# A change to a kernel

A Trainium2 kernel in raw Bass. Each change is traced through the code before it is run; then its result is given, and at the end why.

## The inputs

From the reference program:

~~~python
kernel_name = 'mk_xattn_ffn_d1_seqx_r8_b5b2c8'
~~~

The reference program's inputs, by name, type and shape:

~~~text
x: float32 [8, 128, 512]
ctx_4096: float32 [8, 128, 512]
pos_BxS2: int32 [8, 128]
mask_BxSxS2_ik0: int32 [8, 128, 128]
L0_xattn_Wq: float32 [512, 4096]
L0_xattn_Wk: float32 [512, 1024]
L0_xattn_Wv: float32 [512, 1024]
L0_xattn_Wo: float32 [4096, 512]
L0_ffn_router_weight: float32 [64, 512]
L0_ffn_router_bias: float32 [64]
L0_ffn_expert_bias: float32 [64, 512]
~~~

## The kernel

This version passes the check below. Parts that the changes do not touch are left out, as marked.

~~~python
from contextlib import ExitStack
import numpy as np
import concourse.bass as bass
from concourse import mybir
F32 = mybir.dt.float32
F32R = mybir.dt.float32r
BF16 = mybir.dt.bfloat16
I32 = mybir.dt.int32
ALU = mybir.AluOpType
ACT = mybir.ActivationFunctionType
X_AXIS = mybir.AxisListType.X
B, S, E = 8, 128, 512
KV, GH, D = 8, 4, 128
NX, TOP = 64, 8
MAX_POS, THETA = 512, 10000.0
EPS = 1e-5
SCALE = float(D) ** -0.5
MASKED = -(2.0**100)
P = 128
W = 512
C = E // P
T = B * S
HALF = D // 2
HB = W // S
NH = T // W
KB = KV // GH
STEPS = KV * B
QT = KV * NH * GH
AHEAD = 7
FIRST = 2
U_CTX = 0
U_TAB = U_CTX + B
U_K = U_TAB + 2 * NH
U_V = U_K + KV * NH
U_Q = U_V + KB * B
X_AFTER = 5
RA, RB = 2, 4
A_Q = KV
B_O = KB * C
FF = 4
WK = 4
def xattn_ffn(nc, x, ctx, pos, mask, rope, wq, wk, wv, wo, router, router_bias, expert_bias, out):
    with ExitStack() as stack:
        kib = 1024
        base = -(-nc.sbuf_base // 32) * 32
        def at(name, cols, dt, offset, parts=P):
            return nc.alloc_sbuf_tensor_at(name, [parts] + cols, dt, offset=base + int(offset * kib))
        def bank(name):
            return stack.enter_context(nc.psum_tensor(name, [P, W], F32))
        def sem(name):
            return stack.enter_context(nc.semaphore(name))
        xT_hi = at("xT_hi", [C, T], F32R, 0)
        xT_lo = at("xT_lo", [C, T], F32R, 16)
        resid = at("resid", [B, E], F32, 32)
        cosT = at("cosT", [T], F32, 48)
        sinT = at("sinT", [T], F32, 52)
        mask_bias = at("mask_bias", [B, S], BF16, 56)
        kT = at("kT", [KV, T], F32, 58)
        values = at("values", [B, KV * D], F32, 90)
        table = at("table", [B, 2 * D], F32, 90)
        mask_in = at("mask_in", [B, S], I32, 98)
        router_in = at("router_in", [E], F32, 106, NX)
        ctx_in = at("ctx_in", [B, E], F32, 74)
# ... lines 64 to 71 left out
        wv_hi = [at("wv0_hi", [C, W], F32R, 122), at("wv1_hi", [C, W], F32R, 138)]
        wv_lo = [at("wv0_lo", [C, W], F32R, 130), at("wv1_lo", [C, W], F32R, 146)]
        wq_hi = at("wq_hi", [GH, C, D], F32R, 122)
        wq_lo = at("wq_lo", [GH, C, D], F32R, 130)
        wk_hi = at("wk_hi", [WK, C, D], F32R, 138)
        wk_lo = at("wk_lo", [WK, C, D], F32R, 146)
        qT = at("qT", [2, GH, W], F32, 138)
        ctxT_hi = at("ctxT_hi", [C, T], F32R, 154)
        ctxT_lo = at("ctxT_lo", [C, T], F32R, 170)
# ... lines 81 to 89 left out
        ring_a = at("ring_a", [RA, W], F32, 186)
# ... lines 91 to 93 left out
        ident = at("ident", [P], F32, 202)
        routerT = at("routerT", [C, NX], F32, 202.5)
        ebias = at("ebias", [E], F32, 203.5, NX)
        ones = at("ones", [P], F32, 206.75, 1)
        rbias = at("rbias", [NX], F32, 205.5, 1)
# ... lines 99 to 102 left out
        x_stats = at("x_stats", [B, 6], F32, 206)
        x_mv = at("x_mv", [B, 2], F32, 206.1875)
        x_var = at("x_var", [B], F32, 206.25)
        x_rstd = at("x_rstd", [B], F32, 206.28125)
        power = at("power", [B], F32, 206.3125)
        negmax = at("negmax", [2, GH], F32, 206.34375)
        sums = at("sums", [2, GH], F32, 206.375)
        rsum = at("rsum", [2, GH], F32, 206.40625)
        ff_stats = at("ff_stats", [6], F32, 206.4375)
        ff_mv = at("ff_mv", [2], F32, 206.46875)
        ff_var = at("ff_var", [1], F32, 206.5)
        ff_rstd = at("ff_rstd", [1], F32, 206.53125)
        ff_negmax = at("ff_negmax", [1], F32, 206.5625)
        ff_sum = at("ff_sum", [1], F32, 206.59375)
        ff_rsum = at("ff_rsum", [1], F32, 206.625)
        ff_top = at("ff_top", [TOP], F32, 206.65625)
        ff_wsum = at("ff_wsum", [2], F32, 206.6875)
        assert base + int(207.25 * kib) <= nc.sbuf_usable_end
        proj = [bank("proj0"), bank("proj1")]
        score = [bank("score0"), bank("score1")]
        probT = bank("probT")
        attnT = bank("attnT")
        outp = [bank("outp0"), bank("outp1")]
        x_bank = [probT, attnT]
        dma_a = [sem(f"dma_a{i}") for i in range(RA)]
        dma_b = [sem(f"dma_b{i}") for i in range(RB)]
        dma_x = [sem(f"dma_x{i}") for i in range(NH)]
        dma_ctx = [sem(f"dma_ctx{i}") for i in range(B // 2)]
        dma_pos = sem("dma_pos")
        dma_mask = sem("dma_mask")
# ... lines 133 to 137 left out
        ones_done = sem("ones_done")
        power_done = sem("power_done")
        pos_wrapped = sem("pos_wrapped")
        pos_summed = sem("pos_summed")
        pos_done = sem("pos_done")
        x_counted = sem("x_counted")
        x_averaged = sem("x_averaged")
        var_done = sem("var_done")
        rstd_done = sem("rstd_done")
        norm_done = sem("norm_done")
        router_ps = sem("router_ps")
        router_done = sem("router_done")
        proj_done = sem("proj_done")
        ctx_hi = sem("ctx_hi")
        x_ps = sem("x_ps")
        x_hi = sem("x_hi")
        x_lo = sem("x_lo")
        proj_free = sem("proj_free")
        rot_done = sem("rot_done")
        sin_done = sem("sin_done")
        rope_done = sem("rope_done")
        a_hi = sem("a_hi")
        a_lo = sem("a_lo")
        b_hi = sem("b_hi")
        b_lo = sem("b_lo")
# ... lines 163 to 196 left out
        f_mix = sem("f_mix")
        f_scaled = sem("f_scaled")
        f_added = sem("f_added")
        f_out = sem("f_out")
        block = stack.enter_context(nc.Block())
        def wait_ring(eng, sems, r, ring):
            r0, g, per = r if isinstance(r, tuple) else (r, 0, 0)
            eng.wait_ge(sems[r0 % ring], 16 * (r0 // ring + 1) + g * (16 * per // ring))
        def heads(tile):
            return tile.rearrange("p (h k) -> p h k", h=GH)
        def chunks(tile):
            return tile.rearrange("p (c k) -> p c k", c=C)
        @block.sync
        def _(sp):
            def load_wo(g, h):
                sp.wait_ge(b_lo, B_O - RB + h + 1 + g * GH)
                sp.dma_start(ring_b[:, h, :], wo[bass.ds(g * (GH * D) + h * D, D), :]).then_inc(dma_b[h % RB], 16)
            def load_wq(g, h):
                sp.wait_ge(a_lo, A_Q - RA + h + 1 + g * GH)
                sp.dma_start(ring_a[:, h % RA, :], wq[bass.ds(g * (GH * P) + h * P, P), :]).then_inc(dma_a[h % RA], 16)
            def load_wv(i):
                half, c = i // C, i % C
                sp.dma_start(ring_b[:, i % RB, :], wv[c * P:(c + 1) * P, half * W:(half + 1) * W]).then_inc(dma_b[i % RB], 16)
            for i in range(B // 2):
                sp.dma_start(ctx_in[:, 2 * i:2 * i + 2, :], ctx[2 * i:2 * i + 2].rearrange("b s e -> s b e")).then_inc(dma_ctx[i], 16)
                if i < RA:
                    sp.dma_start(ring_a[:, i, :], wk[i]).then_inc(dma_a[i], 16)
            for r in range(RA, KV):
                sp.wait_ge(a_lo, r - RA + 1)
                sp.dma_start(ring_a[:, r % RA, :], wk[r]).then_inc(dma_a[r % RA], 16)
                if r == RA:
                    for half in range(NH):
                        rows = slice(half * HB, (half + 1) * HB)
                        sp.dma_start(resid[:, rows, :], x[rows].rearrange("b s e -> s b e")).then_inc(dma_x[half], 16)
                    for i in range(RB):
                        load_wv(i)
            for i in range(RB, KB * C):
                sp.wait_ge(b_lo, i - RB + 1)
                load_wv(i)
            load_wq(0, 0)
            load_wq(0, 1)
            for h in range(GH):
                load_wo(0, h)
            load_wq(0, 2)
            load_wq(0, 3)
            load_wq(1, 0)
            load_wq(1, 1)
            def stream(g):
                for h in range(GH):
                    load_wo(g + 1, h)
                load_wq(g + 1, 2)
                load_wq(g + 1, 3)
            with sp.Fori(0, KV - 2) as g:
                stream(g)
                load_wq(g + 2, 0)
                load_wq(g + 2, 1)
            stream(KV - 2)
            for b in range(B):
                sp.wait_ge(f_out, b + 1)
                sp.dma_start(out[b], ff_out[:, b % 2, :]).then_inc(dma_out[b % 2], 16)
            for stored in dma_out:
                sp.wait_ge(stored, 16 * B // 2)
        @block.gpsimd
        def _(pool):
            def rotate(k, half):
                k0, g, per = k
                pool.wait_ge(rot_done, k0 + 1 + g * per)
                pool.tensor_tensor(rot[:, k0 % 2, :], rot[:, k0 % 2, :], sinT[:, half * W:(half + 1) * W],
                                   ALU.mult).then_inc(sin_done, 1)
            def lo_a(dst, hi, slot, count):
                pool.wait_ge(a_hi, count)
                pool.tensor_tensor(dst, chunks(ring_a[:, slot, :]), hi.bitcast(F32), ALU.subtract).then_inc(a_lo, 1)
            def lo_b(dst, hi, slot, count):
                pool.wait_ge(b_hi, count)
                pool.tensor_tensor(dst, ring_b[:, slot, :], hi.bitcast(F32), ALU.subtract).then_inc(b_lo, 1)
            pool.memset(ident[:, :], 0.0).then_inc(ident_done, 1)
            pool.memset(power[:, :], -0.5).then_inc(power_done, 1)
            pool.memset(ones[:, :], 1.0).then_inc(ones_done, 1)
            pool.wait_ge(ident_done, 1)
            pool.affine_select(out=ident[:, :], in_=ident[:, :], compare_op=ALU.not_equal, fill=1.0, base=0,
                               pattern=[[-1, P]], channel_multiplier=1).then_inc(ident_done, 1)
            pool.wait_ge(pos_done, 1)
            for b in range(B):
                pool.indirect_dma_start(table[:, b, :], None, rope,
                                        bass.IndirectOffsetOnAxis(ap=pos_idx[:, b:b + 1], axis=0),
                                        bounds_check=MAX_POS - 1).then_inc(dma_table[b], 16)
            for g in range(2):
                lo_a(wk_lo[:, g % WK], wk_hi[:, g % WK], g % RA, g + 1)
            for g in range(KV):
                for half in range(NH):
                    if g == 0 and half == 0:
                        pool.wait_ge(proj_free, U_TAB + 2 * NH)
                    rotate((g * NH + half, 0, 0), half)
                if g + 2 < KV:
                    lo_a(wk_lo[:, (g + 2) % WK], wk_hi[:, (g + 2) % WK], g % RA, g + 3)
                if 3 <= g < 3 + C:
                    i = g - 3
                    lo_b(wv_lo[0][:, i, :], wv_hi[0][:, i, :], i % RB, i + 1)
            pool.wait_ge(power_done, 1)
            pool.wait_ge(var_done, 1)
            pool.tensor_tensor(x_rstd[:, :], x_var[:, :], power[:, :], ALU.pow).then_inc(rstd_done, 1)
            for i in range(C, 2 * C):
                lo_b(wv_lo[1][:, i - C, :], wv_hi[1][:, i - C, :], i % RB, i + 1)
            for h in range(GH):
                lo_a(wq_lo[:, h], wq_hi[:, h], h % RA, A_Q + h + 1)
            def soften(p, count):
                pool.wait_ge(rsum_done, count)
                pool.tensor_tensor(probs[:, p], probs[:, p], rsum[:, p, :].unsqueeze(2).broadcast_to([P, GH, S]),
                                   ALU.mult).then_inc(soft_done, 1)
            def lo_v(g, b, first):
                n = b + g * B
                pool.wait_ge(vhi_done, n + 1)
                if not (first and b < 2):
                    pool.wait_ge(pv_done, n - 1)
                pool.tensor_tensor(v_lo[:, b % 2, :], values[:, b, bass.ds(g * D, D)], v_hi[:, b % 2, :].bitcast(F32),
                                   ALU.subtract).then_inc(vlo_done, 1)
            for j in range(AHEAD):
                rotate((KV * NH + j, 0, 0), j // GH % NH)
# ... lines 315 to 337 left out
            def ffn(b):
                if b >= 3:
                    ffn_add(b - 3)
                if 1 <= b < B + 1:
                    ffn_rstd(b - 1)
            def ffn_rstd(b):
                pool.wait_ge(f_var, b + 1)
                if b >= 1:
                    pool.wait_ge(f_x, b)
                pool.tensor_tensor(ff_rstd[:, :], ff_var[:, :], power[:, 0:1], ALU.pow).then_inc(f_rstd, 1)
            def ffn_add(b):
                pool.wait_ge(f_scaled, b + 1)
                pool.tensor_tensor(resid[:, b, :], ff_x[:, b % FF, :], resid[:, b, :], ALU.add).then_inc(f_added, 1)
            for b in range(B):
                step(0, b, first=True)
# ... lines 353 to 360 left out
        def _(act):
            def swap_halves(u, k, done_before=True):
                u0, k0, g, per = u[0], k, u[1], u[2]
                act.wait_ge(proj_done, u0 + 1 + g * per)
                if k0 >= 2:
                    act.wait_ge(rope_done, k0 - 1 + g * per)
                act.activation(rot[0:HALF, k0 % 2, :], proj[u0 % 2][HALF:P, :], ACT.Copy)
                act.activation(rot[HALF:P, k0 % 2, :], proj[u0 % 2][0:HALF, :], ACT.Copy).then_inc(rot_done, 1)
            def hi_a(dst, slot):
                act.activation(dst, chunks(ring_a[:, slot, :]), ACT.Copy).then_inc(a_hi, 1)
            def hi_b(dst, slot):
                act.activation(dst, ring_b[:, slot, :], ACT.Copy).then_inc(b_hi, 1)
            def hi_x(b):
                act.wait_ge(x_ps, b + 1)
                act.activation(xT_hi[:, :, b * S:(b + 1) * S], chunks(x_bank[b % 2][:, :]), ACT.Copy).then_inc(x_hi, 1)
            act.dma_start(pos_in[:, :], pos).then_inc(dma_pos, 16)
            act.dma_start(mask_in[:, :, :], mask).then_inc(dma_mask, 16)
            act.dma_start(router_in[:, :], router).then_inc(dma_router, 16)
            act.dma_start(ebias[:, :], expert_bias).then_inc(dma_ffn, 16)
            act.dma_start(rbias[:, :], router_bias.unsqueeze(0)).then_inc(dma_ffn, 16)
            for b in range(B):
                act.wait_ge(proj_done, U_CTX + b + 1)
                act.activation(ctxT_hi[:, :, b * S:(b + 1) * S], chunks(proj[b % 2][:, :]), ACT.Copy).then_inc(ctx_hi, 1)
            for g in range(2):
                wait_ring(act, dma_a, g, RA)
                hi_a(wk_hi[:, g % WK], g % RA)
            for g in range(KV):
                for half in range(NH):
                    k = g * NH + half
                    swap_halves((U_K + k, 0, 0), k)
                if g + 2 < KV:
                    wait_ring(act, dma_a, g + 2, RA)
                    hi_a(wk_hi[:, (g + 2) % WK], g % RA)
                if 3 <= g < 3 + C:
                    i = g - 3
                    wait_ring(act, dma_b, i, RB)
                    hi_b(wv_hi[0][:, i, :], i % RB)
            for i in range(C, 2 * C):
                wait_ring(act, dma_b, i, RB)
                hi_b(wv_hi[1][:, i - C, :], i % RB)
            for b in range(B - GH):
                hi_x(b)
            act.wait_ge(proj_done, U_V + B)
            for h in range(GH):
                wait_ring(act, dma_a, A_Q + h, RA)
                hi_a(wq_hi[:, h], h % RA)
                hi_x(B - GH + h)
            def exps(p, count, first=False):
                act.wait_ge(max_done, count)
                if not first:
                    act.wait_ge(pt_done, count - FIRST)
                for h in range(GH):
                    last = act.activation(probs[:, p, h, :], heads(score[p][:, :])[:, h, :], ACT.Exp,
                                          bias=negmax[:, p, h:h + 1], accum_out=sums[:, p, h:h + 1])
                last.then_inc(exp_done, 1)
            def hi_v(g, b, first):
                if not (first and b < 2):
                    act.wait_ge(pv_done, b + g * B - 1)
                act.activation(v_hi[:, b % 2, :], values[:, b, bass.ds(g * D, D)], ACT.Copy).then_inc(vhi_done, 1)
            def hi_p(n, first):
                act.wait_ge(pt_done, n + 1)
                if not first:
                    act.wait_ge(pv_done, n)
                act.activation(pT_hi[:, :], probT[:, :], ACT.Copy).then_inc(pt_hi, 1)
            def hi_wo(g, h):
                wait_ring(act, dma_b, (B_O + h, g, GH), RB)
                hi_b(wo_hi[:, h, :], h)
            act.wait_ge(proj_done, U_Q)
            for j in range(AHEAD):
                swap_halves((U_Q + j, 0, 0), KV * NH + j)
# ... lines 431 to 437 left out
            def step(g, b, first=False, last=False):
# ... lines 439 to 445 left out
                if b < GH and not last:
                    wait_ring(act, dma_a, (A_Q + GH + b, g, GH), RA)
                    act.wait_ge(proj_done, U_Q + GH + b + 1 + g * B)
                    hi_a(wq_hi[:, b], b % RA)
                if b == 0 and not first:
# ... lines 451 to 458 left out
                if not (first and b == 0):
                    act.wait_ge(o_done, n * GH)
                act.activation(oT_hi[:, :], attnT[:, :], ACT.Copy).then_inc(ot_hi, 1)
                if first and b == 0:
                    hi_v(0, 1, True)
# ... lines 464 to 467 left out
            def ffn(b, part):
                if part == 0 and b >= 3:
                    ffn_scale(b - 3)
                if part == 0 and b >= 2:
                    ffn_xT(b - 2)
                if part == 0 and b >= 3:
                    ffn_kept(b - 3)
                if part == 1 and b >= 2:
                    ffn_exp(b - 2)
            def ffn_xT(b):
                act.wait_ge(f_xT, b + 1)
                if b >= 1:
                    act.wait_ge(f_logit, b)
                act.activation(ff_xT[:, :], proj[0][:, :], ACT.Copy).then_inc(f_xTs, 1)
            def ffn_scale(b):
                act.wait_ge(f_wsum, b + 1)
                act.activation(ff_x[:, b % FF, :], ff_x[:, b % FF, :], ACT.Copy,
                               scale=ff_wsum[:, b % 2:b % 2 + 1]).then_inc(f_scaled, 1)
            def ffn_exp(b):
                act.wait_ge(f_max, b + 1)
                if b >= 1:
                    act.wait_ge(f_prob, b)
                act.activation(ff_exp[:, :], proj[0][:, 0:NX], ACT.Exp, bias=ff_negmax[:, :],
                               accum_out=ff_sum[:, :]).then_inc(f_exp, 1)
            def ffn_kept(b):
                act.wait_ge(f_keptT, b + 1)
                if b >= 1:
                    act.wait_ge(f_mix, b)
                act.activation(ff_keptT[:, :], proj[1][0:NX, 0:S], ACT.Copy).then_inc(f_keptTs, 1)
            for b in range(B):
                step(0, b, first=True)
# ... lines 499 to 512 left out
        def _(dve):
            def times_cos(u, k, g, per, dst, half):
                dve.wait_ge(rot_done, k + 1 + g * per)
                dve.tensor_tensor(dst, proj[u % 2][:, :], cosT[:, half * W:(half + 1) * W],
                                  ALU.mult).then_inc(proj_free, 1)
            def add_rotated(u, k, g, per, dst):
                dve.wait_ge(sin_done, k + 1 + g * per)
                dve.wait_ge(proj_free, u + 1 + g * per)
                dve.tensor_tensor(dst, dst, rot[:, k % 2, :], ALU.add).then_inc(rope_done, 1)
            dve.wait_ge(dma_pos, 16)
            dve.tensor_scalar(pos_wrap[:, :], pos_in[:, :], 0.0, float(MAX_POS), ALU.is_lt, ALU.mult).then_inc(pos_wrapped, 1)
            dve.wait_ge(pos_wrapped, 1)
            dve.tensor_tensor(pos_sum[:, :], pos_in[:, :], pos_wrap[:, :], ALU.add).then_inc(pos_summed, 1)
            dve.wait_ge(pos_summed, 1)
            dve.tensor_scalar(pos_idx[:, :], pos_sum[:, :], 0.0, float(MAX_POS - 1), ALU.max, ALU.min).then_inc(pos_done, 1)
            for b in range(B):
                rows = slice(b * S, (b + 1) * S)
                dve.wait_ge(ctx_hi, b + 1)
                dve.tensor_tensor(ctxT_lo[:, :, rows], chunks(proj[b % 2][:, :]), ctxT_hi[:, :, rows].bitcast(F32),
                                  ALU.subtract).then_inc(proj_free, 1)
            for i in range(2 * NH):
                u = U_TAB + i
                dve.wait_ge(proj_done, u + 1)
                dst = (cosT, sinT)[i // NH]
                dve.tensor_copy(dst[:, i % NH * W:(i % NH + 1) * W], proj[u % 2][:, :]).then_inc(proj_free, 1)
            dve.wait_ge(router_ps, 1)
            dve.tensor_copy(routerT[:, :, :], score[0][:, 0:C * NX].rearrange("p (c k) -> p c k", c=C)).then_inc(router_done, 1)
            dve.wait_ge(dma_mask, 16)
            dve.tensor_scalar(mask_bias[:, :, :], mask_in[:, :, :], 0.0, MASKED, ALU.is_equal, ALU.mult).then_inc(router_done, 1)
            for g in range(KV):
                for half in range(NH):
                    k = g * NH + half
                    dst = kT[:, g, half * W:(half + 1) * W]
                    times_cos(U_K + k, k, 0, 0, dst, half)
                    add_rotated(U_K + k, k, 0, 0, dst)
                if g % HB == 0:
                    dve.wait_ge(dma_x[g // HB], 16)
                dve.bn_stats(x_stats[:, g, :], resid[:, g, :]).then_inc(x_counted, 1)
            dve.wait_ge(x_counted, B)
            for b in range(B):
                dve.bn_aggr(x_mv[:, b, :], x_stats[:, b, :]).then_inc(x_averaged, 1)
            dve.wait_ge(x_averaged, B)
            dve.tensor_scalar(x_var[:, :], x_mv[:, :, 1], EPS, None, ALU.add).then_inc(var_done, 1)
            def copy_values(i):
                half, b = i // B, i % B
                dve.wait_ge(proj_done, U_V + i + 1)
                dve.tensor_copy(values[:, b, half * W:(half + 1) * W], proj[i % 2][:, :]).then_inc(proj_free, 1)
            def normalise_x(b):
                if b >= 2:
                    dve.wait_ge(x_ps, b - 1)
                dve.tensor_scalar(x_norm[:, b % 2, :], resid[:, b, :], x_mv[:, b, 0:1], x_rstd[:, b:b + 1],
                                  ALU.subtract, ALU.mult).then_inc(norm_done, 1)
            def lo_x(b):
                rows = slice(b * S, (b + 1) * S)
                dve.wait_ge(x_hi, b + 1)
                dve.tensor_tensor(xT_lo[:, :, rows], chunks(x_bank[b % 2][:, :]), xT_hi[:, :, rows].bitcast(F32),
                                  ALU.subtract).then_inc(x_lo, 1)
            for i in range(KB * B):
                copy_values(i)
                if i == 0:
                    dve.wait_ge(rope_done, KV * NH)
                    dve.wait_ge(rstd_done, 1)
                if 0 <= i - X_AFTER + 2 < B:
# ... lines 576 to 578 left out
            def rope_query(b0, g, part):
                j = b0
                half = j // GH
                dst = qT[:, half % 2, j % GH, :]
                if part == 0:
                    times_cos(U_Q + j, KV * NH + j, g, B, dst, half % NH)
                else:
                    add_rotated(U_Q + j, KV * NH + j, g, B, dst)
            def mask_scores(p, b, count):
                dve.wait_ge(qk_done, count)
                dve.scalar_tensor_tensor(heads(score[p][:, :]), heads(score[p][:, :]), SCALE,
                                         mask_bias[:, b, :].unsqueeze(1).broadcast_to([P, GH, S]),
                                         ALU.mult, ALU.add).then_inc(masked, 1)
            def row_max(p, count, first=False):
                dve.wait_ge(masked, count)
                if not first:
                    dve.wait_ge(exp_done, count - 2)
                dve.tensor_reduce(negmax[:, p, :], heads(score[p][:, :]), X_AXIS, ALU.max, negate=True).then_inc(max_done, 1)
            def invert_sums(p, count, first=False):
                dve.wait_ge(exp_done, count)
                if not first:
                    dve.wait_ge(soft_done, count - 2)
                dve.reciprocal(rsum[:, p, :], sums[:, p, :]).then_inc(rsum_done, 1)
# ... lines 602 to 610 left out
            def accumulate(b, count, first):
                dve.wait_ge(o_done, count * GH)
                if not first:
                    dve.wait_ge(acc_done, count - B)
                dve.tensor_tensor(resid[:, b, :], resid[:, b, :], outp[b % 2][:, :], ALU.add).then_inc(acc_done, 1)
            def lo_p(n, first=False):
                dve.wait_ge(pt_hi, n + 1)
                if not first:
                    dve.wait_ge(pv_done, n)
                dve.tensor_tensor(pT_lo[:, :], probT[:, :], pT_hi[:, :].bitcast(F32), ALU.subtract).then_inc(pt_lo, 1)
            def lo_o(n, first=False):
                dve.wait_ge(ot_hi, n + 1)
                if not first:
                    dve.wait_ge(o_done, n * GH)
                dve.tensor_tensor(oT_lo[:, :], attnT[:, :], oT_hi[:, :].bitcast(F32), ALU.subtract).then_inc(ot_lo, 1)
            rope_query(AHEAD - 1, 0, 0)
            lo_p(0, True)
# ... lines 628 to 660 left out
            def ffn(b, part):
                if part == 0 and b >= 3:
                    ffn_keep(b - 3)
                if part == 1 and b >= 1:
                    ffn_stats(b - 1)
                if part == 2 and b >= 2:
                    ffn_max(b - 2)
                if part == 2 and b >= 1:
                    ffn_norm(b - 1)
                if part == 2 and b >= 3:
                    ffn_out(b - 3)
            def ffn_stats(b):
                dve.wait_ge(acc_done, B * (KV - 1) + b + 1)
                dve.bn_stats(ff_stats[:, :], resid[:, b, :]).then_inc(f_stats, 1)
                dve.wait_ge(f_stats, b + 1)
                if b >= 1:
                    dve.wait_ge(f_x, b)
                dve.bn_aggr(ff_mv[:, :], ff_stats[:, :]).then_inc(f_mv, 1)
                dve.wait_ge(f_mv, b + 1)
                if b >= 1:
                    dve.wait_ge(f_rstd, b)
                dve.tensor_scalar(ff_var[:, :], ff_mv[:, 1:2], EPS, None, ALU.add).then_inc(f_var, 1)
            def ffn_norm(b):
                dve.wait_ge(f_rstd, b + 1)
                if b >= FF:
                    dve.wait_ge(f_xT, b - FF + 1)
                    dve.wait_ge(f_added, b - FF + 1)
                dve.tensor_scalar(ff_x[:, b % FF, :], resid[:, b, :], ff_mv[:, 0:1], ff_rstd[:, :],
                                  ALU.subtract, ALU.mult).then_inc(f_x, 1)
            def ffn_max(b):
                dve.wait_ge(f_logit, b + 1)
                if b >= 1:
                    dve.wait_ge(f_exp, b)
                dve.tensor_reduce(ff_negmax[:, :], proj[0][:, 0:NX], X_AXIS, ALU.max, negate=True).then_inc(f_max, 1)
            def ffn_keep(b):
                dve.wait_ge(f_exp, b + 1)
                dve.reciprocal(ff_rsum[:, :], ff_sum[:, :]).then_inc(f_rsum, 1)
                dve.wait_ge(f_rsum, b + 1)
                dve.tensor_scalar(ff_prob[:, :], ff_exp[:, :], ff_rsum[:, :], None, ALU.mult).then_inc(f_prob, 1)
                dve.wait_ge(f_prob, b + 1)
                dve.max(ff_top[:, :], ff_prob[:, :]).then_inc(f_top, 1)
# ... lines 702 to 707 left out
                if b >= 1:
                    dve.wait_ge(f_keptT, b)
                dve.tensor_tensor(ff_kept[:, :], ff_prob[:, :], ff_rest[:, :], ALU.subtract).then_inc(f_kept, 1)
            def ffn_out(b):
                dve.wait_ge(f_mix, b + 1)
                dve.wait_ge(f_added, b + 1)
                if b >= 2:
                    dve.wait_ge(dma_out[b % 2], 16 * (b // 2))
                dve.tensor_tensor(ff_out[:, b % 2, :], resid[:, b, :], proj[1][:, :], ALU.add).then_inc(f_out, 1)
            for b in range(1, B):
                step(0, b, first=True)
# ... lines 719 to 731 left out
            ffn_out(B - 1)
        @block.tensor
        def _(pe):
            def three(ps, pairs):
                for i, (s_hi, s_lo, m_hi, m_lo) in enumerate(pairs):
                    pe.matmul(ps, s_hi, m_hi, start=i == 0, stop=False)
                    pe.matmul(ps, s_hi, m_lo, start=False, stop=False)
                    last = pe.matmul(ps, s_lo, m_hi, start=False, stop=i == len(pairs) - 1)
                return last
            def bank_free(u):
                if u >= 2:
                    pe.wait_ge(proj_free, u - 1)
            def transposed(u, tile):
                bank_free(u)
                for c in range(C):
                    last = pe.transpose(proj[u % 2][:, c * P:(c + 1) * P], tile[c], ident[:, :])
                last.then_inc(proj_done, 1)
            pe.wait_ge(ident_done, 2)
            for b in range(B):
                pe.wait_ge(dma_ctx[b // 2], 16)
                transposed(U_CTX + b, [ctx_in[:, b, c * P:(c + 1) * P] for c in range(C)])
            for b in range(B):
                pe.wait_ge(dma_table[b], 16)
            for i in range(2 * NH):
                kind, half = i // NH, i % NH
                transposed(U_TAB + i, [table[:, half * HB + b, kind * D:(kind + 1) * D] for b in range(HB)])
            pe.wait_ge(dma_router, 16)
            for c in range(C):
                last = pe.transpose(score[0][:, c * NX:(c + 1) * NX], router_in[:, c * P:(c + 1) * P], ident[0:NX, 0:NX])
            last.then_inc(router_ps, 1)
            for g in range(KV):
                pe.wait_ge(a_lo, g + 1)
                for half in range(NH):
                    u = U_K + g * NH + half
                    bank_free(u)
                    cols = slice(half * W, (half + 1) * W)
                    three(proj[u % 2][:, :], [(wk_hi[:, g % WK, c, :], wk_lo[:, g % WK, c, :],
                                               ctxT_hi[:, c, cols], ctxT_lo[:, c, cols]) for c in range(C)]).then_inc(proj_done, 1)
            for i in range(KB * B):
                half, b = i // B, i % B
                if b == 0:
                    pe.wait_ge(b_lo, (half + 1) * C)
                u = U_V + i
                bank_free(u)
                rows = slice(b * S, (b + 1) * S)
                three(proj[u % 2][:, :], [(ctxT_hi[:, c, rows], ctxT_lo[:, c, rows],
                                           wv_hi[half][:, c, :], wv_lo[half][:, c, :]) for c in range(C)]).then_inc(proj_done, 1)
                t = i - X_AFTER
                if 0 <= t < B:
                    pe.wait_ge(norm_done, t + 1)
                    if t >= 2:
                        pe.wait_ge(x_lo, t - 1)
                    for c in range(C):
                        last = pe.transpose(x_bank[t % 2][:, c * P:(c + 1) * P], x_norm[:, t % 2, c * P:(c + 1) * P], ident[:, :])
                    last.then_inc(x_ps, 1)
            def project_query(b0, g):
                h, half = b0 % GH, b0 // GH % NH
                if half == 0:
                    pe.wait_ge(a_lo, A_Q + b0 // B * GH + h + 1 + g * GH)
                pe.wait_ge(proj_free, U_Q + b0 - 1 + g * B)
                cols = slice(half * W, (half + 1) * W)
                three(proj[b0 % 2][:, :], [(wq_hi[:, h, c, :], wq_lo[:, h, c, :],
                                            xT_hi[:, c, cols], xT_lo[:, c, cols]) for c in range(C)]).then_inc(proj_done, 1)
            def scores(b0, g, first=False):
                p, b = b0 % 2, b0 % B
                half = b0 // HB
                pe.wait_ge(rope_done, KV * NH + (half + 1) * GH + g * B)
                if not first:
                    pe.wait_ge(exp_done, b0 - 1 + g * B)
                for h in range(GH):
                    last = pe.matmul(score[p][:, h * S:(h + 1) * S], qT[:, half % 2, h, b % HB * S:(b % HB + 1) * S],
                                     kT[:, b0 // B + g, b * S:(b + 1) * S], start=True, stop=True)
                last.then_inc(qk_done, 1)
            def step(g, b, first=False, last=False):
# ... lines 806 to 822 left out
                if not (first and b == 0):
                    pe.wait_ge(ot_lo, n)
                three(attnT[:, :], [(v_hi[:, b % 2, :], v_lo[:, b % 2, :], pT_hi[:, :], pT_lo[:, :])]).then_inc(pv_done, 1)
                if not (last and b + AHEAD >= B) and not (first and b == 0):
                    project_query(b + AHEAD, g)
                if last:
                    ffn(b, 1)
            def output(b, n, first, fresh, g):
                pe.wait_ge(ot_lo, n + 1)
                if not first:
                    pe.wait_ge(acc_done, n - 1)
                for h in range(GH):
                    if fresh:
                        pe.wait_ge(b_lo, KB * C + h + 1 + g * GH)
                    cols = slice(h * S, (h + 1) * S)
                    w = (wo_hi[:, h, :], wo_lo[:, h, :])
                    pe.matmul(outp[b % 2][:, :], oT_hi[:, cols], w[0], start=h == 0, stop=False)
                    pe.matmul(outp[b % 2][:, :], oT_hi[:, cols], w[1], start=False, stop=False)
                    pe.matmul(outp[b % 2][:, :], oT_lo[:, cols], w[0], start=False, stop=h == GH - 1).then_inc(o_done, 1)
            def ffn(b, part):
                if part == 0 and b >= 2:
                    ffn_xT(b - 2)
                if part == 0 and b >= 3:
                    ffn_kept(b - 3)
                if part == 1 and b >= 2:
                    ffn_logits(b - 2)
                if part == 1 and b >= 3:
                    ffn_mix(b - 3)
            def ffn_xT(b):
                pe.wait_ge(f_x, b + 1)
                if b == 0:
                    pe.wait_ge(proj_free, U_Q + QT - 1)
                else:
                    pe.wait_ge(f_exp, b)
                for c in range(C):
                    last = pe.transpose(proj[0][:, c * P:(c + 1) * P], ff_x[:, b % FF, c * P:(c + 1) * P], ident[:, :])
                last.then_inc(f_xT, 1)
            def ffn_logits(b):
                pe.wait_ge(f_xTs, b + 1)
                if b == 0:
                    pe.wait_ge(ones_done, 1)
                    pe.wait_ge(dma_ffn, 32)
                for c in range(C):
                    pe.matmul(proj[0][:, 0:NX], ff_xT[:, c * P:(c + 1) * P], routerT[:, c, :], start=c == 0, stop=False)
                pe.matmul(proj[0][:, 0:NX], ones[:, :], rbias[:, :], start=False, stop=True).then_inc(f_logit, 1)
            def ffn_kept(b):
                pe.wait_ge(f_kept, b + 1)
                if b == 0:
                    pe.wait_ge(proj_free, U_Q + QT)
                else:
                    pe.wait_ge(f_out, b)
                pe.transpose(proj[1][0:NX, 0:S], ff_kept[:, :], ident[:, :]).then_inc(f_keptT, 1)
            def ffn_mix(b):
                pe.wait_ge(f_keptTs, b + 1)
                pe.matmul(proj[1][:, :], ff_keptT[:, :], ebias[:, :], start=True, stop=True).then_inc(f_mix, 1)
            for j in range(AHEAD):
                if j % GH == 0:
                    pe.wait_ge(x_lo, (j // GH + 1) * HB)
                project_query(j, 0)
                if j == GH:
                    pe.wait_ge(router_done, 2)
                if GH <= j < GH + FIRST:
                    scores(j - GH, 0, True)
# ... lines 886 to 900 left out
def rope_table():
    inv = (np.float32(1.0) / np.float32(THETA) ** (np.arange(0, D, 2, dtype=np.float32) / np.float32(D))).astype(np.float32)
    angle = np.arange(MAX_POS, dtype=np.float32)[:, None] * inv[None, :]
    cos, sin = np.cos(angle), np.sin(angle)
    return np.concatenate([cos, cos, -sin, sin], axis=1).astype(np.float32)
def kernel(x, ctx_4096, pos_BxS2, mask_BxSxS2_ik0, L0_xattn_Wq, L0_xattn_Wk, L0_xattn_Wv, L0_xattn_Wo,
# ... lines 907 to 909 left out
    def tiled(w, n):
        return w.reshape(C, P, n, D).transpose(2, 1, 0, 3).reshape(n, P, C * D)
# ... lines 912 to 927 left out
    ins = [nc.dram_tensor(k, a.shape, mybir.dt.from_np(a.dtype), kind="ExternalInput").ap() for k, a in arrays.items()]
    out = nc.dram_tensor("out", (B, S, E), F32, kind="ExternalOutput").ap()
# ... lines 930 to 932 left out
~~~

## The check

Each version is built for the chip and then run in the instruction-level simulator with its race detector on. The run must end, and the outputs must be finite and agree with the reference within bounds. A version can fail by a data race, a semaphore race, a deadlock, NaN or inf, wrong values, a read of memory that it has not written, or a refusal by the build. The simulator fills memory that was never written with NaN and refuses most reads of bytes that still belong to an earlier tile. The race detector takes semaphore waits and drains, with what follows from them, as order. Queue order serves between TensorE's matmuls and transposes, except in the row-tile case below; on another engine it does not order a compute instruction's write after an earlier compute instruction's read, whatever the distance. It also counts as data races, when nothing orders them, two engines on one PSUM bank and 32-partition quadrant, reads included; two matmuls from different row tiles of one tiling mode into one bank and quadrant; and two Pool instructions in which different Q7 cores both read or both write the same 16 partitions, the cores being counted from each operand's start partition. A wait on an engine's compute instruction covers its earlier compute instructions. Most reads of SBUF or PSUM bytes last written under another tensor's name are refused, padding included.

## Change 1, to the kernel above

~~~diff
--- before.py
+++ after.py
@@ -28,12 +28,12 @@
 QT = KV * NH * GH
 AHEAD = 7
 FIRST = 2
-U_CTX = 0
-U_TAB = U_CTX + B
-U_K = U_TAB + 2 * NH
+U_K = 0
 U_V = U_K + KV * NH
 U_Q = U_V + KB * B
 X_AFTER = 5
+KEYS = [(0, 0), (1, 0), (0, 1), (1, 1)] + [(g, half) for g in range(2, KV) for half in range(NH)]
+EARLY = HB + 2
 RA, RB = 2, 4
 A_Q = KV
 B_O = KB * C
@@ -117,6 +117,7 @@
         ff_rsum = at("ff_rsum", [1], F32, 206.625)
         ff_top = at("ff_top", [TOP], F32, 206.65625)
         ff_wsum = at("ff_wsum", [2], F32, 206.6875)
+        warm = at("warm", [1], F32, 206.71875)
         assert base + int(207.25 * kib) <= nc.sbuf_usable_end
         proj = [bank("proj0"), bank("proj1")]
         score = [bank("score0"), bank("score1")]
@@ -147,6 +148,8 @@
         norm_done = sem("norm_done")
         router_ps = sem("router_ps")
         router_done = sem("router_done")
+        early_done = sem("early_done")
+        early_free = sem("early_free")
         proj_done = sem("proj_done")
         ctx_hi = sem("ctx_hi")
         x_ps = sem("x_ps")
@@ -206,6 +209,10 @@
             return tile.rearrange("p (h k) -> p h k", h=GH)
         def chunks(tile):
             return tile.rearrange("p (c k) -> p c k", c=C)
+        def early_ctx(b):
+            return b // HB * EARLY + b % HB
+        def early_table(half, kind):
+            return half * EARLY + HB + kind
         @block.sync
         def _(sp):
             def load_wo(g, h):
@@ -224,10 +231,15 @@
             for r in range(RA, KV):
                 sp.wait_ge(a_lo, r - RA + 1)
                 sp.dma_start(ring_a[:, r % RA, :], wk[r]).then_inc(dma_a[r % RA], 16)
-                if r == RA:
+                if r == RA + 1:
+                    sp.wait_ge(dma_table[B - 1], 16)
                     for half in range(NH):
                         rows = slice(half * HB, (half + 1) * HB)
                         sp.dma_start(resid[:, rows, :], x[rows].rearrange("b s e -> s b e")).then_inc(dma_x[half], 16)
+                    sp.dma_start(mask_in[:, :, :], mask).then_inc(dma_mask, 16)
+                    sp.dma_start(router_in[:, :], router).then_inc(dma_router, 16)
+                    sp.dma_start(ebias[:, :], expert_bias).then_inc(dma_ffn, 16)
+                    sp.dma_start(rbias[:, :], router_bias.unsqueeze(0)).then_inc(dma_ffn, 16)
                     for i in range(RB):
                         load_wv(i)
             for i in range(RB, KB * C):
@@ -280,18 +292,16 @@
                 pool.indirect_dma_start(table[:, b, :], None, rope,
                                         bass.IndirectOffsetOnAxis(ap=pos_idx[:, b:b + 1], axis=0),
                                         bounds_check=MAX_POS - 1).then_inc(dma_table[b], 16)
-            for g in range(2):
-                lo_a(wk_lo[:, g % WK], wk_hi[:, g % WK], g % RA, g + 1)
-            for g in range(KV):
-                for half in range(NH):
-                    if g == 0 and half == 0:
-                        pool.wait_ge(proj_free, U_TAB + 2 * NH)
-                    rotate((g * NH + half, 0, 0), half)
-                if g + 2 < KV:
-                    lo_a(wk_lo[:, (g + 2) % WK], wk_hi[:, (g + 2) % WK], g % RA, g + 3)
-                if 3 <= g < 3 + C:
-                    i = g - 3
-                    lo_b(wv_lo[0][:, i, :], wv_hi[0][:, i, :], i % RB, i + 1)
+            for k, (g, half) in enumerate(KEYS):
+                if g == 0:
+                    pool.wait_ge(early_free, (half + 1) * EARLY)
+                rotate((k, 0, 0), half)
+                if k % NH == NH - 1:
+                    i = k // NH
+                    if i + 2 < KV:
+                        lo_a(wk_lo[:, (i + 2) % WK], wk_hi[:, (i + 2) % WK], i % RA, i + 3)
+                    if 3 <= i < 3 + C:
+                        lo_b(wv_lo[0][:, i - 3, :], wv_hi[0][:, i - 3, :], (i - 3) % RB, i - 2)
             pool.wait_ge(power_done, 1)
             pool.wait_ge(var_done, 1)
             pool.tensor_tensor(x_rstd[:, :], x_var[:, :], power[:, :], ALU.pow).then_inc(rstd_done, 1)
@@ -374,27 +384,29 @@
                 act.wait_ge(x_ps, b + 1)
                 act.activation(xT_hi[:, :, b * S:(b + 1) * S], chunks(x_bank[b % 2][:, :]), ACT.Copy).then_inc(x_hi, 1)
             act.dma_start(pos_in[:, :], pos).then_inc(dma_pos, 16)
-            act.dma_start(mask_in[:, :, :], mask).then_inc(dma_mask, 16)
-            act.dma_start(router_in[:, :], router).then_inc(dma_router, 16)
-            act.dma_start(ebias[:, :], expert_bias).then_inc(dma_ffn, 16)
-            act.dma_start(rbias[:, :], router_bias.unsqueeze(0)).then_inc(dma_ffn, 16)
-            for b in range(B):
-                act.wait_ge(proj_done, U_CTX + b + 1)
-                act.activation(ctxT_hi[:, :, b * S:(b + 1) * S], chunks(proj[b % 2][:, :]), ACT.Copy).then_inc(ctx_hi, 1)
+            act.wait_ge(power_done, 1)
+            act.activation(warm[:, :], power[:, 0:1], ACT.Exp)
+            def hi_ctx(b):
+                act.wait_ge(early_done, early_ctx(b) + 1)
+                act.activation(ctxT_hi[:, :, b * S:(b + 1) * S], chunks(outp[early_ctx(b) % 2][:, :]), ACT.Copy).then_inc(ctx_hi, 1)
             for g in range(2):
+                for b in range(g * 2, g * 2 + 2):
+                    hi_ctx(b)
                 wait_ring(act, dma_a, g, RA)
-                hi_a(wk_hi[:, g % WK], g % RA)
-            for g in range(KV):
-                for half in range(NH):
-                    k = g * NH + half
-                    swap_halves((U_K + k, 0, 0), k)
-                if g + 2 < KV:
-                    wait_ring(act, dma_a, g + 2, RA)
-                    hi_a(wk_hi[:, (g + 2) % WK], g % RA)
-                if 3 <= g < 3 + C:
-                    i = g - 3
-                    wait_ring(act, dma_b, i, RB)
-                    hi_b(wv_hi[0][:, i, :], i % RB)
+                hi_a(wk_hi[:, g], g)
+            for k in range(KV * NH):
+                swap_halves((U_K + k, 0, 0), k)
+                if k == 0:
+                    for b in range(HB, B):
+                        hi_ctx(b)
+                if k % NH == NH - 1:
+                    i = k // NH
+                    if i + 2 < KV:
+                        wait_ring(act, dma_a, i + 2, RA)
+                        hi_a(wk_hi[:, (i + 2) % WK], i % RA)
+                    if 3 <= i < 3 + C:
+                        wait_ring(act, dma_b, i - 3, RB)
+                        hi_b(wv_hi[0][:, i - 3, :], (i - 3) % RB)
             for i in range(C, 2 * C):
                 wait_ring(act, dma_b, i, RB)
                 hi_b(wv_hi[1][:, i - C, :], i % RB)
@@ -525,29 +537,42 @@
             dve.tensor_tensor(pos_sum[:, :], pos_in[:, :], pos_wrap[:, :], ALU.add).then_inc(pos_summed, 1)
             dve.wait_ge(pos_summed, 1)
             dve.tensor_scalar(pos_idx[:, :], pos_sum[:, :], 0.0, float(MAX_POS - 1), ALU.max, ALU.min).then_inc(pos_done, 1)
-            for b in range(B):
+            def lo_ctx(b):
                 rows = slice(b * S, (b + 1) * S)
                 dve.wait_ge(ctx_hi, b + 1)
-                dve.tensor_tensor(ctxT_lo[:, :, rows], chunks(proj[b % 2][:, :]), ctxT_hi[:, :, rows].bitcast(F32),
-                                  ALU.subtract).then_inc(proj_free, 1)
-            for i in range(2 * NH):
-                u = U_TAB + i
-                dve.wait_ge(proj_done, u + 1)
-                dst = (cosT, sinT)[i // NH]
-                dve.tensor_copy(dst[:, i % NH * W:(i % NH + 1) * W], proj[u % 2][:, :]).then_inc(proj_free, 1)
-            dve.wait_ge(router_ps, 1)
-            dve.tensor_copy(routerT[:, :, :], score[0][:, 0:C * NX].rearrange("p (c k) -> p c k", c=C)).then_inc(router_done, 1)
-            dve.wait_ge(dma_mask, 16)
-            dve.tensor_scalar(mask_bias[:, :, :], mask_in[:, :, :], 0.0, MASKED, ALU.is_equal, ALU.mult).then_inc(router_done, 1)
-            for g in range(KV):
-                for half in range(NH):
-                    k = g * NH + half
-                    dst = kT[:, g, half * W:(half + 1) * W]
-                    times_cos(U_K + k, k, 0, 0, dst, half)
-                    add_rotated(U_K + k, k, 0, 0, dst)
-                if g % HB == 0:
-                    dve.wait_ge(dma_x[g // HB], 16)
-                dve.bn_stats(x_stats[:, g, :], resid[:, g, :]).then_inc(x_counted, 1)
+                dve.tensor_tensor(ctxT_lo[:, :, rows], chunks(outp[early_ctx(b) % 2][:, :]), ctxT_hi[:, :, rows].bitcast(F32),
+                                  ALU.subtract).then_inc(early_free, 1)
+            def copy_table(half):
+                for kind, dst in enumerate((cosT, sinT)):
+                    e = early_table(half, kind)
+                    dve.wait_ge(early_done, e + 1)
+                    dve.tensor_copy(dst[:, half * W:(half + 1) * W], outp[e % 2][:, :]).then_inc(early_free, 1)
+            for g in range(2):
+                for b in range(g * 2, g * 2 + 2):
+                    lo_ctx(b)
+                dve.wait_ge(a_hi, g + 1)
+                dve.tensor_tensor(wk_lo[:, g], chunks(ring_a[:, g, :]), wk_hi[:, g].bitcast(F32), ALU.subtract).then_inc(a_lo, 1)
+            copy_table(0)
+            for k, (g, half) in enumerate(KEYS):
+                dst = kT[:, g, half * W:(half + 1) * W]
+                if g == 0:
+                    dve.wait_ge(early_free, (half + 1) * EARLY)
+                times_cos(U_K + k, k, 0, 0, dst, half)
+                add_rotated(U_K + k, k, 0, 0, dst)
+                if k == 0:
+                    for b in range(HB, B):
+                        lo_ctx(b)
+                    copy_table(1)
+                if k % NH == NH - 1:
+                    b = k // NH
+                    if b % HB == 0:
+                        dve.wait_ge(dma_x[b // HB], 16)
+                    dve.bn_stats(x_stats[:, b, :], resid[:, b, :]).then_inc(x_counted, 1)
+                if k == KV:
+                    dve.wait_ge(dma_mask, 16)
+                    dve.tensor_scalar(mask_bias[:, :, :], mask_in[:, :, :], 0.0, MASKED, ALU.is_equal, ALU.mult).then_inc(router_done, 1)
+                    dve.wait_ge(router_ps, 1)
+                    dve.tensor_copy(routerT[:, :, :], chunks(score[0][:, 0:C * NX])).then_inc(router_done, 1)
             dve.wait_ge(x_counted, B)
             for b in range(B):
                 dve.bn_aggr(x_mv[:, b, :], x_stats[:, b, :]).then_inc(x_averaged, 1)
@@ -741,32 +766,44 @@
             def bank_free(u):
                 if u >= 2:
                     pe.wait_ge(proj_free, u - 1)
-            def transposed(u, tile):
-                bank_free(u)
+            def early(e, tile):
+                if e >= 2:
+                    pe.wait_ge(early_free, e - 1)
                 for c in range(C):
-                    last = pe.transpose(proj[u % 2][:, c * P:(c + 1) * P], tile[c], ident[:, :])
-                last.then_inc(proj_done, 1)
+                    last = pe.transpose(outp[e % 2][:, c * P:(c + 1) * P], tile[c], ident[:, :])
+                last.then_inc(early_done, 1)
+            def transpose_ctx(b):
+                if b % 2 == 0:
+                    pe.wait_ge(dma_ctx[b // 2], 16)
+                early(early_ctx(b), [ctx_in[:, b, c * P:(c + 1) * P] for c in range(C)])
+            def transpose_table(half):
+                for b in range(half * HB, (half + 1) * HB):
+                    pe.wait_ge(dma_table[b], 16)
+                for kind in range(2):
+                    early(early_table(half, kind), [table[:, half * HB + b, kind * D:(kind + 1) * D] for b in range(HB)])
             pe.wait_ge(ident_done, 2)
-            for b in range(B):
-                pe.wait_ge(dma_ctx[b // 2], 16)
-                transposed(U_CTX + b, [ctx_in[:, b, c * P:(c + 1) * P] for c in range(C)])
-            for b in range(B):
-                pe.wait_ge(dma_table[b], 16)
-            for i in range(2 * NH):
-                kind, half = i // NH, i % NH
-                transposed(U_TAB + i, [table[:, half * HB + b, kind * D:(kind + 1) * D] for b in range(HB)])
-            pe.wait_ge(dma_router, 16)
-            for c in range(C):
-                last = pe.transpose(score[0][:, c * NX:(c + 1) * NX], router_in[:, c * P:(c + 1) * P], ident[0:NX, 0:NX])
-            last.then_inc(router_ps, 1)
-            for g in range(KV):
+            for b in range(HB):
+                transpose_ctx(b)
+            for k, (g, half) in enumerate(KEYS):
                 pe.wait_ge(a_lo, g + 1)
-                for half in range(NH):
-                    u = U_K + g * NH + half
-                    bank_free(u)
-                    cols = slice(half * W, (half + 1) * W)
-                    three(proj[u % 2][:, :], [(wk_hi[:, g % WK, c, :], wk_lo[:, g % WK, c, :],
-                                               ctxT_hi[:, c, cols], ctxT_lo[:, c, cols]) for c in range(C)]).then_inc(proj_done, 1)
+                if k == 0:
+                    pe.wait_ge(early_free, HB)
+                if k == 2:
+                    for b in range(HB, B):
+                        transpose_ctx(b)
+                    transpose_table(1)
+                    pe.wait_ge(early_free, EARLY + HB)
+                bank_free(U_K + k)
+                cols = slice(half * W, (half + 1) * W)
+                three(proj[(U_K + k) % 2][:, :], [(wk_hi[:, g % WK, c, :], wk_lo[:, g % WK, c, :],
+                                                   ctxT_hi[:, c, cols], ctxT_lo[:, c, cols]) for c in range(C)]).then_inc(proj_done, 1)
+                if k == 0:
+                    transpose_table(0)
+                if k == KV:
+                    pe.wait_ge(dma_router, 16)
+                    for c in range(C):
+                        last = pe.transpose(score[0][:, c * NX:(c + 1) * NX], router_in[:, c * P:(c + 1) * P], ident[0:NX, 0:NX])
+                    last.then_inc(router_ps, 1)
             for i in range(KB * B):
                 half, b = i // B, i % B
                 if b == 0:
~~~

### Trace

1. Hunks, in order.
- Constants: `U_CTX` and `U_TAB` go; `U_K = 0`, so `U_V = 16` and `U_Q = 32`. `KEYS` gives the K-unit order, and `EARLY = 6`.
- `warm`: 4 bytes per partition at 206.71875 KiB. New semaphores `early_done` and `early_free`; index helpers `early_ctx` and `early_table`.
- SP: x, mask, router, ebias, rbias and the first four wv loads move to r == 3, after a wait on `dma_table[7]`.
- Pool: loses `wk_lo` for g = 0, 1; rotates in `KEYS` order.
- ACT: loses four DMAs; gains a warm Exp; `hi_ctx` reads `outp`; ctx 4..7 follow swap 0.
- DVE: `lo_ctx`, two wk_lo subtractions, `copy_table`, `KEYS` loop, mask and router at k == 8.
- PE: early transposes into `outp`, interleaved with the K units.

2. Early numbering. ctx 0..3 are e = 0..3, table half 0 is 4 and 5, ctx 4..7 are 6..9, and table half 1 is 10 and 11. PE issues `transpose_ctx` 0..3, unit k = 0, `transpose_table(0)`, unit 1, then ctx 4..7 and `transpose_table(1)` at k == 2: order 0..11. DVE increments `early_free` in the same order, 1..12. Both semaphores have one incrementing engine, so no wait can be met by a different increment.

3. Could PE overwrite an `outp` bank still being read? `early(e)` waits `early_free >= e - 1`, which is completion of e-2, the last user of that bank. For e = 8 that is 7, `lo_ctx(4)`. `lo_ctx` itself waits `ctx_hi >= b + 1`, so ACT's read of the bank is finished before DVE reads and before PE returns. ACT and DVE never share the bank at once. The later `output` matmuls come after PE has waited on `proj_free` values that DVE posts after all twelve releases. Closed.

4. Does each K unit see its operands? k = 0, (0,0): `a_lo >= 1` covers wk_hi and wk_lo of 0; `early_free >= 4` covers ctx 0..3 hi and lo, columns 0:512. k = 1, (1,0): `a_lo >= 2`. k = 2, (0,1): `early_free >= EARLY + HB` = 10, and ctx 7 is e = 9, released at 10. k = 3, (1,1): same columns. From k = 4, g = k // 2: k = 8 needs `a_lo >= 5`, posted by Pool after rotate 5 with `lo_a` of index 4. Closed.

5. cosT and sinT: half 0 is complete at `early_free` 6 and half 1 at 12. Pool and DVE both wait `(half + 1) * EARLY` at g == 0, which is k = 0 (6) and k = 2 (12). Units 1 and 3 use halves already covered. DVE waits on its own copies explicitly, which the Trainium skill asks for on a same-engine read after write.

6. Two engines now increment `a_lo`. DVE posts 1 and 2, Pool from 3. Can Pool's first come before DVE's second? Pool's `lo_a` of 2 waits `a_hi >= 3`; ACT reaches that after swap 1, `proj_done >= 2`, and PE's unit 1 waited `a_lo >= 2`. The increments are totally ordered. SP's `a_lo >= 1` and `>= 2` free ring slots 0 and 1 after DVE's reads, and DVE waited `a_hi`, so ACT's reads are covered.

7. wk slots. ACT writes index 4 into slot 0 after swap 5 (`proj_done >= 6`); the last reader of slot 0 is unit 2. Index 5 into slot 1 after swap 7; its last reader is unit 3. Index 6, slot 2, after swap 9; last reader unit 5. Pool's lo writes follow the same `a_hi`. DVE's old write of wk_lo slot 0 precedes Pool's through `a_lo`, PE, `proj_done`, `a_hi`. wv1 overlays wk at 138 only after swap 15.

8. Deadlock at start? DVE: `lo_ctx` 0,1, wk 0, `lo_ctx` 2,3, wk 1, then `copy_table(0)` waits `early_done` 5 and 6. PE issues those after unit 0, which needs only `a_lo` 1 and `early_free` 4: available. ACT: swap 0 needs `proj_done` 1, then `hi_ctx(4)` needs `early_done` 7. PE reaches e = 6 after unit 1 (no bank wait) with `early_free >= 5`, from `copy_table(0)`. DVE's unit 0 needs rot_done 1 and sin_done 1; Pool's rotate 0 needs `early_free >= 6`, ready. Then DVE runs `lo_ctx(4)` to release e = 8. `copy_table(1)` needs 11 and 12; PE needs `early_free` 9 and 10 for those. No cycle.

9. Deadlock through x? DVE at k = 1 waits `dma_x[0]`. SP issues it at r = 3 after `a_lo >= 2`, already posted by DVE, and `dma_table[7]`, whose gather needs only `pos_done`. wk[3] is started before that wait. At r = 4 SP wants `a_lo >= 3`, from Pool after rotate 1, independent of x. At k == 8 DVE waits `dma_mask` and `router_ps`; PE posts the latter right after unit 8, needing `dma_router` only. No cycle.

10. Overlays. `ctx_in` at 74..90 lies under kT g = 4..7. Units 0..3 write kT at 58..66; g = 4 comes at k = 8, with `rot_done >= 9`, hence after PE's ctx transposes. `table` 90..98, `mask_in` 98..102 and `router_in` 106..108 lie under `values`, first written after `proj_done >= 17`. The table and router reads are PE's, earlier in order. The mask read is DVE's own: does a wait cover it? PE's units 11 and later wait `proj_free` values posted after it, so `proj_done` covers it. Mask is DMA-written at r == 3, before any value exists. The tensors of lines 64 to 71, 81 to 89, 91 to 93 and 99 to 102 are left out.

11. `proj` counts: only K units now post before V, sixteen in all, so `U_V + i + 1` and `proj_free >= u - 1` agree. All bases are even, as `proj[i % 2]` and `proj[b0 % 2]` require. Rotation slot k % 2 agrees on ACT, Pool and DVE; swap k waits `rope_done >= k - 1`. `add_rotated` waits its own `proj_free`.

12. Router and mask: both increments of `router_done` still come from DVE, and PE waits 2 before scores touch `score[0]`. `chunks` over 256 columns gives 4 by 64, matching `routerT`. `dma_ffn` is waited at the full 32. bn_stats runs at odd k with b = 0..7, `x_counted` reaching 8.

13. Warm Exp: `power[:, 0:1]` is [P, 1], written before `power_done`; `warm` occupies bytes 211680..211684, between `ff_wsum` (ends 211656) and `ones` (211712). Nobody reads it. Its bias is left at the default; whether the builder needs a constant there is not shown, a small residual risk. DVE's new wk subtraction has two SBUF inputs from partition 0, legal.

14. Weighing: no fault found. The riskiest new access is PE's unit 2 reading ctxT columns 512..1023, closed by `pe.wait_ge(early_free, EARLY + HB)`, with the two-engine `a_lo` next, closed by the `a_hi` chain. The forecast is a pass, with residual doubt from unseen allocations and the warm bias.

Verdict before the run: it passes the check (chance of passing: 90 in 100).

### Result

The version passed the check.

## Why change 1 passed

A near version failed with a data race:

~~~text
RaceCondition: Single-core race (core 0)
READ(cosT_52) without proper synchronization with prior op WRITE(cosT_52) which is DVE instruction #10, but this READ is only synchronized with DVE instructions through #8.
Prior Instruction I-1633 : DVE TensorCopy wait:S[early_done]>=5 out=[dt.float32@cosT_52_set:[[1024, 128], [1, 512]]] in=[dt.float32@outp0_set:[[512, 128], [1, 512]]]  update:S[early_free]++1
Current Instruction I-1637 : DVE TensorTensor wait:S[rot_done]>=1 out=[dt.float32@kT_55_set:[[8192, 128], [1, 512]]] in=[dt.float32@proj0_set:[[512, 128], [1, 512]], dt.float32@cosT_52_set:[[1024, 128], [1, 512]]] op=AluOpType.mult  update:S[proj_free]++1
~~~

From that version to this one:

~~~diff
--- before.py
+++ after.py
@@ -232,5 +232,6 @@
                 sp.wait_ge(a_lo, r - RA + 1)
                 sp.dma_start(ring_a[:, r % RA, :], wk[r]).then_inc(dma_a[r % RA], 16)
-                if r == RA:
+                if r == RA + 1:
+                    sp.wait_ge(dma_table[B - 1], 16)
                     for half in range(NH):
                         rows = slice(half * HB, (half + 1) * HB)
@@ -555,4 +556,6 @@
             for k, (g, half) in enumerate(KEYS):
                 dst = kT[:, g, half * W:(half + 1) * W]
+                if g == 0:
+                    dve.wait_ge(early_free, (half + 1) * EARLY)
                 times_cos(U_K + k, k, 0, 0, dst, half)
                 add_rotated(U_K + k, k, 0, 0, dst)
~~~

The likeliest break is DVE reading its own table copy. `copy_table(0)` writes `cosT` columns 0:512, and k = 0's `times_cos` then reads them. Both are on the DVE queue, with no other engine's wait between that covers the copy.

This version adds `dve.wait_ge(early_free, (half + 1) * EARLY)`: 6 at k = 0 and 12 at k = 2, the counts once each half's cos and sin copies have completed.

The near version lacks it, and its message names the pair: DVE instruction #10 writes `cosT`, and the read is synchronized only through #8. Counting from one, #8 is `lo_ctx(3)`, which posts `early_free` 4. That is the value PE waits for before unit 0, so `rot_done>=1` carries only that much order.

In the kernel before the change, table copies incremented `proj_free`. Unit `U_K` = 12 waited for 11, covering the cos copies (9 and 10), and `proj_done` and `rot_done` carried this back to DVE. Moving the copies to `outp` and `early_free` cut that chain.

The deciding rule is in the message and in the Vector engine page of the Trainium skill: queue order does not make a same-engine read after write safe. The SP hunk does not touch this pair.

On a chip. No chip run of this version is shown, and a pass in the simulator leaves that open.

The trace in hindsight. The forecast was right. Step 5 decided it, naming the waits 6 and 12 and the same-engine read after write; step 14 chose other accesses as riskiest, but the real one was closed. The recounts hold: twelve early units, `ctx_in` reused at k = 8, the mask read covered from unit 11, `warm` at byte 211680. The pass settles, for the checker, the doubt in step 13 about the Exp's default bias, and finds no fault in the overlays with tensors on left-out lines noted in step 10. What the SP wait on `dma_table[B - 1]` is for is not shown by the printed lines; no run with it alone removed is shown.

To carry over. When a change moves DVE's copies to another bank and semaphore, check whether DVE's own later read of what they write was ordered only through the old semaphore's chain via PE and ACT, and that a wait that covers the producer's completion, or an explicit drain, replaces it.
